# A change to a kernel

A Trainium2 kernel in Tile for eight cores. Each change is traced through the code before it is run; then its result is given, and at the end why.

## The inputs

From the reference program:

~~~python
kernel_name = 'mk_adj_preln_d4_adj_128_52b722'
~~~

The reference program's inputs, by name, type and shape, before any split over the cores:

~~~text
x: bfloat16 [3327, 128]
adj: bfloat16 [3327, 3327]
L0_gnn_Wq: bfloat16 [1024, 128]
L0_gnn_Wk: bfloat16 [1024, 128]
L0_gnn_Wv: bfloat16 [1024, 128]
L0_gnn_Wo: bfloat16 [128, 1024]
L1_gnn_embed: bfloat16 [128, 128]
L1_gnn_layer: bfloat16 [256, 128]
L1_gnn_embed_bias: bfloat16 [128]
L1_gnn_layer_bias: bfloat16 [128]
L2_gnn_weight: bfloat16 [128, 128]
L2_gnn_bias: bfloat16 [128]
L3_gnn_W_in: bfloat16 [128, 128]
L3_gnn_W_out: bfloat16 [128, 128]
~~~

## The kernel

This version passes the check below. Parts that the changes do not touch are left out, as marked.

~~~python
import math
import concourse.bass as bass
from concourse import mybir
from concourse.masks import make_identity
BF = mybir.dt.bfloat16
FP = mybir.dt.float32
A = mybir.AluOpType
F = mybir.ActivationFunctionType
AX = mybir.AxisListType
N = 3327
NB = 416
MT = 26
RL = 448
HS = 16
BLK = [(512 * i, 512) for i in range(6)] + [(3072, 256)]
GT = RL * 128 + 3328
SCALE = 128 ** -0.5
QK_BOUND = 20.0
ADJ_BOUND = 20.0
ROW_BOUND = 10.0
H1 = 1.0 - 34 * 2.0 ** -24
HA = 1.0 - 4 * 2.0 ** -24
LOGS = "natural_log_exp_and_others"
def input_shard_spec():
    return {}
def kernel(tc, ins, outs):
# ... lines 27 to 29 left out
    def pool(name, bufs, **kw):
        cm = tc.tile_pool(name=name, bufs=bufs, **kw)
        return cm, cm.__enter__()
# ... lines 33 to 37 left out
    accs = [psA.tile([128, 512], FP, name=f"acc{i}") for i in range(2)]
    par = [0]
    qpl, kpl = (dram.tile([8, GT], BF, name=n) for n in ("qpl", "kpl"))
    vfl = dram.tile([GT * 8], BF, name="vfl")
    exo = dram.tile([8, 16, 128], FP, name="exo")
    opl = dram.tile([9, 53376], FP, name="opl")
    edr = [dram.tile([8, 128, MT * w // 8], BF, name=f"edr{b}") for b, (_, w) in enumerate(BLK)]
    def S3(dt=FP):
        if dt == FP:
            return psS.tile([128, 3, 512], FP, name="S")
        return psS.tile([128, 3, 1024], BF, name="S")
    def aux(dt=FP):
        t = accs[1 - par[0]]
        return t[:] if dt == FP else t[:].bitcast(BF)
    cur = {}
# ... lines 53 to 59 left out
    ident = const.tile([128, 128], BF, name="ident")
    WoT = const.tile([128, 8, 128], BF, name="WoT")
    xo = const.tile([104, 4, 128], BF, name="xo")
    x1 = const.tile([104, 4, 128], FP, name="x1")
    mhalf = const.tile([128, 4], FP, name="mhalf")
    att_cm, att = pool("att", 1)
    V_sb = att.tile([128, HS, MT, 9], BF, name="V_sb")
# ... lines 67 to 72 left out
    def eprep_load(b, eng=nc.sync):
        n0, w = BLK[b]
        r = w // 8
        an = esp.tile([64, 3328], BF, name="an52", bufs=1)
# ... lines 77 to 85 left out
    def eprep_part(b, t0, t1):
        r = BLK[b][1] // 8
        st = {}
        def tr(i0, i1):
            if i0 == t0:
                st["ps"] = aux(BF)
                if t0 == 0:
                    mine[b] = esp.tile([128, MT, r], BF, name="mine")
            av = an52[b][:].rearrange("n (p t) -> n t p", t=MT)
            for i in range(i0, i1):
                nc.tensor.transpose(st["ps"][:, r * (i - t0):r * (i - t0) + r], av[:r, i, :], ident[:r, :r])
        def ex():
            nc.scalar.activation(mine[b][:, t0:t1, :].rearrange("p t n -> p (t n)"), st["ps"][:, :(t1 - t0) * r], F.Exp, scale=2.0)
        return [lambda i=i: tr(i, min(i + 3, t1)) for i in range(t0, t1, 3)] + [ex]
    def bcast(parts):
        with tc.collective(replica_groups=[list(range(8))], shared_outs=[p[0] for p in parts], sems=len(parts)) as cc:
            for p, recv in zip(parts, cc.sems):
                inc = cc.remote_dma_broadcast_einops(p[1], p[2], remote_sem=recv, repeat=p[3])
                cc.wait_inc(recv, inc if isinstance(inc, int) else 16, acquire=[p[0]])
    def flat(m):
        return m.rearrange("p t n -> p (t n)")
    def eprep_send(b):
        bcast([(edr[b][:], edr[b][:], flat(mine[b][:]), "R p f -> S R p f")])
    def next_head():
        bcast([(exo[:], exo[:], cur["ob0"][:16, 0:128], "R p f -> S R p f")])
        nc.sync.dma_start(out=opl[:, 53232:53360], in_=exo[bass.ds(nc.s_assert_within(pid + 1 - is7, 0, 7), 1), 0:9, :].rearrange("a h n -> (a h) n"))
    def new_E(b):
        r = BLK[b][1] // 8
        return ebp.tile([128, 8 * MT * 64], BF, name="E")[:, :8 * MT * r].rearrange("p (r t n) -> p r t n", r=8, t=MT)
    def load_E(b):
        E = new_E(b)
        nc.sync.dma_start(out=E.rearrange("p r t n -> p r (t n)"), in_=edr[b][:, :, :].rearrange("r p f -> p r f"))
        return E
    def load_heads(s):
        K = kq.tile([128, 3328], BF, name="K")
        Q = kq.tile([128, 3328], BF, name="Q")
        nc.vector.memset(K[:, 3327:3328], 0.0)
        nc.vector.memset(Q[:, 3327:3328], 0.0)
        Vr = kq.tile([128, 4, MT * 8], BF, name="Vr")
# ... lines 125 to 134 left out
    with tc.tile_pool(name="pro", bufs=1) as pro, tc.tile_pool(name="pro2", bufs=3) as pro2, tc.tile_pool(name="pro3", bufs=6) as pro3:
        xr = pro.tile([112, 4, 128], BF, name="xr")
# ... lines 137 to 139 left out
        for wname in ("L0_gnn_Wk", "L0_gnn_Wq", "L0_gnn_Wv"):
            wn[wname] = pro2.tile([128, 8, 128], BF, name="wn")
# ... lines 142 to 146 left out
        WN = ("L0_gnn_Wk", "L0_gnn_Wq", "L0_gnn_Wv")
# ... lines 148 to 151 left out
        z = pro.tile([128, 256], BF, name="z")
# ... lines 153 to 155 left out
        for wi, wname in enumerate(WN):
            wt = pro.tile([128, 1024], BF, name=wname + "T")
# ... lines 158 to 169 left out
        hT = pro.tile([128, 4, 112], BF, name="hT")
        def make_hT(a0, a1):
            ps = aux(BF)
            for a in range(a0, a1):
                nc.tensor.transpose(ps[:, a * 112:a * 112 + 112], hb[:, a, :], ident[:112, :112])
            nc.vector.tensor_copy(hT[:, a0:a1, :].rearrange("p a r -> p (a r)"), ps[:, 112 * a0:112 * a1])
        make_hT(0, 1)
        E = new_E(0)
        m0 = mine[0]
        bcast([(E[:, :, 0:7, :], E[:, :, 0:7, :].rearrange("p r t n -> p r (t n)"), flat(m0[:, 0:7, :]), "R p f -> S p R f")])
        def store_nat(wi, a, nat):
            r0 = 112 * a if a < 3 else loc3
            if wi < 2:
                dst = (kpl, qpl)[wi]
                nc.sync.dma_start(out=dst[:, bass.ds(r0 * 128, 112 * 128)].rearrange("h (r w) -> r h w", w=128), in_=nat[:].rearrange("p (h w) -> p h w", h=8))
            else:
                nc.sync.dma_start(out=vfl[bass.ds(r0 * 1024, 112 * 1024)].rearrange("(r f) -> r f", f=1024), in_=nat[:])
        for wi, wname in enumerate(WN):
# ... lines 188 to 190 left out
            nat = pro3.tile([112, 1024], BF, name="nat")
# ... lines 192 to 195 left out
            store_nat(wi, 0, nat)
        layernorm_relu(nc, pro, xr[:], 112, "p1", mhalf, range(1, 4), hb)
        par[0] = 0
        make_hT(1, 4)
# ... lines 200 to 207 left out
        KQ = load_heads(0)
        natq = {}
        def project_steps(a):
            steps = []
            for wi, wname in enumerate(WN):
                for hf in range(2):
                    def mm(wi=wi, wname=wname, hf=hf):
                        p = aux()
                        if hf == 0:
                            natq[wi] = pro3.tile([112, 1024], BF, name="nat")
                        nc.tensor.matmul(p[:112, :], hT[:, a, :], wT[wname][:, 512 * hf:512 * hf + 512], start=True, stop=True)
                        nc.vector.tensor_copy(natq[wi][:, 512 * hf:512 * hf + 512], p[:112, :])
                        if hf == 1:
                            store_nat(wi, a, natq[wi])
                    steps.append([mm, lambda: None, lambda: None])
            return steps
        def zero_tails():
            for dst in (qpl, kpl):
                nc.sync.dma_start(out=dst[:, 416 * 128:].rearrange("h (p f) -> p h f", p=29), in_=z[:29, None, :].broadcast_to([29, 8, 256]))
            for i in range(2):
                nc.sync.dma_start(out=vfl[416 * 1024 + i * 29696:416 * 1024 + (i + 1) * 29696].rearrange("(p f) -> p f", f=256), in_=z[:116, :])
        nblk = len(BLK)
        blocks = [(s, b) for s in range(4) for b in range(nblk)]
        cur.update({"E": {}, "KQ": {}, "fill": [], "batch": []})
        def put_ob(rows, w, stores):
            ob = obp.tile([128, 512], FP, name="ob")
            nc.vector.tensor_copy(ob[:rows, :w], accs[par[0]][:rows, :w])
            for dst, src in stores:
                cur["dma"] = nc.sync.dma_start(out=dst, in_=ob[src])
            return ob
        def block_groups(k):
            s, b = blocks[k]
            n0, w = BLK[b]
            r = w // 8
            acc = accs[k % 2]
            tw_ = 512 // w
            units = [(tp, h) for tp in range(MT // tw_) for h in range(4)]
            G = (len(units) + 2) // 3
            def make(gi):
                grp = units[3 * gi:3 * gi + 3]
                L = len(grp)
                g = {}
                def qk():
                    K, Q = cur["KQ"][s]
                    Kv = K[:].rearrange("e (p t) -> e t p", t=MT)
                    S = g["S"] = S3()
                    for j in range(tw_):
                        for i, (tp, h) in enumerate(grp):
                            nc.tensor.matmul(S[:, i, w * j:w * j + w], Kv[32 * h:32 * h + 8, tw_ * tp + j, :], Q[32 * h:32 * h + 8, n0:n0 + w], start=True, stop=True)
                def soft():
                    E = cur["E"][k]
                    Pg = pb.tile([128, 3, 512], BF, name="Pg")
                    g["act"] = nc.scalar.activation(Pg[:, :L, :], g["S"][:, :L, :], F.Exp, scale=SCALE)
                    Pm = g["P"] = pb.tile([128, 3, 512], BF, name="Pm")
                    a = 0
                    while a < L:
                        tp = grp[a][0]
                        e = a
                        while e < L and grp[e][0] == tp:
                            e += 1
                        for j in range(tw_):
                            nc.vector.tensor_tensor(
                                Pm[:, a:e, w * j:w * j + w].rearrange("p k (r n) -> p k r n", n=r), Pg[:, a:e, w * j:w * j + w].rearrange("p k (r n) -> p k r n", n=r),
                                E[:, None, :, tw_ * tp + j, :].broadcast_to([128, e - a, 8, r]), A.mult)
                        a = e
                def pv():
                    for j in range(tw_):
                        for i, (tp, h) in enumerate(grp):
                            t = tw_ * tp + j
                            nc.tensor.matmul(acc[32 * h:32 * h + 9, :w], V_sb[:, 4 * s + h, t, :], g["P"][:, i, w * j:w * j + w], start=(t == 0), stop=(t == MT - 1), tile_position=(0, 32 * h))
                    if gi == G - 1:
                        nn = min(w, N - n0)
                        ob = put_ob(128, w, [(opl[:, 3327 * (4 * s + h) + n0:3327 * (4 * s + h) + n0 + nn], (slice(32 * h, 32 * h + 9), slice(0, nn))) for h in range(4)])
                        if k == 0:
                            cur["ob0"] = ob
                g.update(qk=qk, soft=soft, pv=pv, k=k, left=G - 1 - gi, first=gi == 0)
                return g
            return [make(gi) for gi in range(G)]
        def run_fill(left):
            batch = cur["batch"]
            if not batch and cur["fill"]:
                if callable(cur["fill"][0]):
                    cur["fill"].pop(0)()
                    return
                if len(cur["fill"][0]) <= left:
                    batch = cur["batch"] = list(cur["fill"].pop(0))
            if batch:
                batch.pop(0)()
        def begin_block(k):
            if k >= nblk - 1 and k + 1 < len(blocks):
                cur["E"][k + 1] = load_E(blocks[k + 1][1])
        pend = []
        def run_blocks(ks, fills, drain):
            def do_pv():
                g = pend.pop(0)
                par[0] = g["k"] % 2
                if g["first"]:
                    assert not cur["batch"], g["k"]
                    cur["fill"][:0] = fills(g["k"])
                g["pv"]()
                run_fill(g["left"])
            for k in ks:
                groups = block_groups(k)
                begin_block(k)
                for g in groups:
                    g["qk"]()
                    g["soft"]()
                    if k == 0 and g["first"]:
                        after_first(g["act"])
                    cur["act"] = g.get("act")
                    pend.append(g)
# ... lines 319 to 323 left out
        NOP = [lambda: None]
        def store_E(b):
            nc.sync.dma_start(out=edr[b][:, :, :].rearrange("r p f -> p r f"), in_=cur["E"][b].rearrange("p r t n -> p r (t n)"))
        def send_direct(b):
            E = cur["E"][b]
            bcast([(E, E.rearrange("p r t n -> p r (t n)"), flat(mine[b][:]), "R p f -> S p R f")])
# ... lines 330 to 332 left out
        def fetch(b):
            cur["E"][b] = load_E(b)
        def after_first(inst):
            with tc.issue_after(inst.ins):
                late_part[-1]()
            E = cur["E"][0][:, :, 7:26, :]
            bcast([(E, E.rearrange("p r t n -> p r (t n)"), flat(m0[:, 7:26, :]), "R p f -> S p R f")])
        def epr(b):
            return [eprep_part(b, 0, 13) + NOP * 2, eprep_part(b, 13, 26) + NOP]
        def make_table(b, first=False):
            h0, h1 = epr(b)
            return [h0, h1] + ([lambda: send_direct(b)] if b == 1 else [lambda: eprep_send(b)]) + ([lambda: eprep_load(b + 1)] if b + 1 < nblk else []) + ([lambda: fetch(b)] if b > 1 else [])
# ... lines 345 to 348 left out
        def fills0(k):
            return side if k == 0 else [next_head] if k == 1 else []
# ... lines 351 to 355 left out
    adjT = late.tile([104, 32, NB], BF, name="adjT")
    adjc = late.tile([104, 32, NB], BF, name="adjc")
    ans = {}
    def own_rows(a):
        an = late.tile([128, 3584], BF, name="an")
        nc.vector.memset(an[:104, 3327:3328], 0.0)
        if a < 3:
            nc.sync.dma_start(out=an[:104, :N], in_=adj[bass.ds(pid * 416 + 104 * a, 104), :])
        else:
            nc.sync.dma_start(out=an[:103, :N], in_=adj[bass.ds(pid * 416 + 312, 103), :])
            nc.sync.dma_start(out=an[103:104, :N], in_=adj[bass.ds(lastrow, 1), :])
        ans[a] = an
    def adjT_piece(a, q):
        st = {}
        def tr(i):
            if i == 0:
                st["ps"] = aux(BF)
            nc.tensor.transpose(st["ps"][:104, 104 * i:104 * i + 104], ans[a][:104, (q + i) * 104:(q + i) * 104 + 104], ident[:104, :104])
            if i == 7:
                nc.vector.tensor_copy(adjT[:, q:q + 8, 104 * a:104 * a + 104], st["ps"][:104, :832].rearrange("p (q n) -> p q n", q=8))
        return [lambda i=i: tr(i) for i in range(8)]
    def load_adjc():
        nc.gpsimd.memset(adjc[:, 31, :], 0.0)
        fl = ins["adj"][:, :].flatten()
        win = fl[bass.ds(pid * 416, 3326 * N)].rearrange("(m q) -> m q", q=N)
        nc.sync.dma_start(out=adjc[:, 0:31, :], in_=win[0:3224, 0:416].rearrange("(q p) n -> p q n", p=104))
        nc.sync.dma_start(out=adjc[:102, 31, :], in_=win[3224:3326, 0:416])
        nc.sync.dma_start(out=adjc[102:103, 31, 0:415], in_=fl[bass.ds(pid * 416 + 3326 * N, 415)][None, :])
    def load_wo():
        wo = late.tile([128, 128, 8], BF, name="wo", tag="wo")
        nc.sync.dma_start(out=wo[:], in_=ins["L0_gnn_Wo"][:, :].rearrange("o (w h) -> o w h", h=8))
        for a in range(3):
            nc.sync.dma_start(out=xo[:, a, :], in_=x[bass.ds(pid * 416 + 104 * a, 104), :])
        nc.sync.dma_start(out=xo[:103, 3, :], in_=x[bass.ds(pid * 416 + 312, 103), :])
        nc.sync.dma_start(out=xo[103:104, 3, :], in_=x[bass.ds(lastrow, 1), :])
        wobox[0] = wo
    wobox = [None]
    def wo_steps():
        st = {}
        def tr(h):
            if h == 0:
                st["ps"] = aux(BF)
            nc.tensor.transpose(st["ps"][:, h * 128:h * 128 + 128], wobox[0][:, :, h], ident[:])
            if h == 7:
                nc.vector.tensor_copy(WoT[:].rearrange("p h w -> p (h w)"), st["ps"])
        return [lambda h=h: tr(h) for h in range(8)]
    lost = {}
    def l0_read(a):
        on = late.tile([104, 9, 128], FP, name="on", tag="on")
        nc.sync.dma_start(out=on[:], in_=opl[:, bass.ds(pid * 16 + 104 * a * 128, 104 * 128)].rearrange("h (p w) -> p h w", w=128))
        rden = late.tile([104, 128], FP, name="rden")
        nc.vector.reciprocal(rden[:], on[:, 8, :])
        nn = late.tile([104, 8, 128], BF, name="nn")
        nc.vector.tensor_tensor(nn[:], on[:, 0:8, :], rden[:, None, :].broadcast_to([104, 8, 128]), A.mult)
        lost[a] = nn
    def l0_steps(a):
        st = {}
        def tr(h):
            if h == 0:
                st["ps"] = aux(BF)
            nc.tensor.transpose(st["ps"][:, 104 * h:104 * h + 104], lost[a][:, h, :], ident[:104, :104])
            if h == 7:
                st["OT"] = late.tile([128, 8, 104], BF, name="OT")
                nc.vector.tensor_copy(st["OT"][:].rearrange("p h r -> p (h r)"), st["ps"][:, :832])
        def mm(h):
            if h == 0:
                st["ps"] = aux()
            nc.tensor.matmul(st["ps"][:104, :128], st["OT"][:, h, :], WoT[:, h, :], start=(h == 0), stop=(h == 7))
            if h == 7:
                nc.vector.tensor_tensor(x1[:, a, :], xo[:, a, :], st["ps"][:104, :128], A.add)
        return [lambda h=h: tr(h) for h in range(8)] + [lambda h=h: mm(h) for h in range(8)]
    stats = late.tile([128, 4], BF, name="stats")
    nc.vector.memset(stats[:, 0:3], 0.0)
    nc.vector.memset(stats[:, 3:4], -1e30)
    rowmax = late.tile([104, 4], BF, name="rowmax")
    foldb = {}
    def new_fold():
        foldb[0] = late.tile([128, 2304], BF, name="fold", tag="on")
    planes = {}
    def fold_steps(P, src, w, dst):
        def halve(i):
            if i == 0:
                new_fold()
            fold = foldb[0]
            n = w >> (i + 1)
            a = src()[:P, 0:n] if i == 0 else fold[:P, 0:n]
            b = src()[:P, n:2 * n] if i == 0 else fold[:P, n:2 * n]
            if i == 0:
                bits = src()[:P, 0:w].bitcast(mybir.dt.int16)
                nc.vector.tensor_scalar(bits, bits, 0x7FFF, None, A.bitwise_and)
            nc.vector.tensor_tensor(fold[:P, 0:n], a, b, A.max)
        def last():
            nc.vector.tensor_reduce(dst, foldb[0][:P, 0:w >> 3], axis=AX.X, op=A.max)
        return [[lambda i=i: halve(i) for i in range(3)] + [last]]
    def row_steps(a):
        st = {}
        def first():
            new_fold()
            nc.vector.tensor_tensor(foldb[0][:104, 0:1664], ans[a][:104, 0:1664], ans[a][:104, 1663:3327], A.max)
        def halve(n):
            fold = foldb[0]
            nc.vector.tensor_tensor(fold[:104, 0:n], fold[:104, 0:n], fold[:104, n:2 * n], A.max)
        def last():
            nc.vector.tensor_reduce(rowmax[:, a:a + 1], foldb[0][:104, 0:208], axis=AX.X, op=A.max)
        return [[first, lambda: halve(832), lambda: halve(416), lambda: halve(208), last]]
    def load_plane(i):
        t = planes[i] = late.tile([128, 3584], BF, name="an")
        nc.sync.dma_start(out=t[:], in_=(qpl, kpl)[i][:, 0:RL * 128].rearrange("h (p f) -> h p f", p=16))
    stat8 = late.tile([128, 8, 4], BF, name="stat8")
    smax = late.tile([128, 4], BF, name="smax")
    sone = late.tile([1, 4], FP, name="sone")
    cmp = late.tile([1, 4], FP, name="cmp")
    flag = late.tile([1, 1], mybir.dt.int32, name="flag")
    def stat_local():
        nc.vector.tensor_reduce(stats[:104, 2:3], rowmax[:], axis=AX.X, op=A.max)
        nrow = late.tile([104, 4], BF, name="nrow")
        nc.vector.tensor_scalar(nrow[:], rowmax[:], -1.0, None, A.mult)
        nc.vector.tensor_reduce(stats[:104, 3:4], nrow[:], axis=AX.X, op=A.max)
    def stat_gather():
        bcast([(stat8[:], stat8[:], stats[:], "R p f -> S p R f")])
        nc.vector.tensor_reduce(smax[:], stat8[:].rearrange("p r c -> p c r"), axis=AX.X, op=A.max)
    def stat_flag():
        ps = aux(BF)
        for c in range(4):
            nc.tensor.transpose(ps[0:1, 128 * c:128 * c + 128], smax[:, c:c + 1], ident[:])
        nc.vector.tensor_reduce(sone[:], ps[0:1, 0:512].rearrange("p (c m) -> p c m", c=4), axis=AX.X, op=A.max)
        nc.vector.tensor_tensor(cmp[:, 0:1], sone[:, 0:1], sone[:, 1:2], A.mult)
        nc.vector.tensor_scalar(cmp[:, 0:1], cmp[:, 0:1], 8.0 * SCALE, QK_BOUND, A.mult, A.is_gt)
        nc.vector.tensor_scalar(cmp[:, 1:2], sone[:, 2:3], ADJ_BOUND, None, A.is_gt)
        nc.vector.tensor_scalar(cmp[:, 2:3], sone[:, 3:4], ROW_BOUND, None, A.is_gt)
        nc.vector.tensor_reduce(cmp[:, 3:4], cmp[:, 0:3], axis=AX.X, op=A.add)
        nc.vector.tensor_copy(flag[:], cmp[:, 3:4])
    tw = Tail(tc, ins, const)
    tw.mh = mhalf
    ones = late.tile([104, 1], BF, name="ones")
    nc.vector.memset(ones[:], 1.0)
    degs = [late.tile([104, 4], FP, name=f"deg{i}") for i in range(2)]
    def deg_steps(i, a):
        st = {}
        def mm(q0):
            if q0 == 0:
                st["ps"] = aux()
            for q in range(q0, q0 + 4):
                nc.tensor.matmul(st["ps"][:104, 0:1], (adjT, adjc)[i][:, q, 104 * a:104 * a + 104], ones[:], start=(q == 0), stop=(q == 31))
            if q0 == 28:
                nc.vector.tensor_copy(degs[i][:, a:a + 1], st["ps"][:104, 0:1])
        return [lambda q=q: mm(q) for q in range(0, 32, 4)] + NOP
    def deg_finish():
        tw.res = []
        for deg in degs:
            mk = tw.ts(deg, 0.0, None, A.is_gt)
            dg = tw.tt(tw.tt(deg, mk), tw.ts(mk, -1.0, 1.0, A.mult, A.add), A.add)
            tw.res.append(tw.rec(dg))
# ... lines 509 to 516 left out
    def later(fn):
        def go():
            with tc.issue_after(cur["dma"].ins):
                fn()
        return go
# ... lines 522 to 545 left out
    with tc.If(unsafe > 0):
        with tc.tile_pool(name="slow", bufs=1) as sp:
            def slow_tile(o, n0, K8, V1, dst):
                q8 = sp.tile([8, 128], BF, name="q8")
                nc.sync.dma_start(out=q8[:], in_=qpl[:, bass.ds(nc.s_assert_within(o + n0, 0, RL * 128), 128)])
                ad = sp.tile([128, 3328], BF, name="ad")
                nc.sync.dma_start(out=ad[:, :N], in_=adj[bass.ds(n0, 128), :])
                lg = sp.tile([128, 3328], FP, name="lg")
                for c0 in range(0, 7, 3):
                    S = S3()
# ... lines 556 to 561 left out
                mx = sp.tile([128, 1], FP, name="mx")
                nc.vector.tensor_reduce(mx[:], lg[:, :N], axis=AX.X, op=A.max)
                nc.vector.tensor_scalar(mx[:], mx[:], -2.0, None, A.mult)
                P = sp.tile([128, 3328], BF, name="P")
                nc.vector.memset(P[:, N:], 0.0)
                nc.scalar.activation(P[:, :N], lg[:, :N], F.Exp, bias=mx[:, 0:1], scale=2.0)
                PT = sp.tile([128, MT, 128], BF, name="PT")
# ... lines 569 to 576 left out
                ob = sp.tile([16, 128], FP, name="ob")
                nc.vector.tensor_copy(ob[:9, :], accs[0][:9, :128])
                nc.sync.dma_start(out=dst, in_=ob[:9, :])
            def slow_kv(o):
                K8 = sp.tile([8, 3328], BF, name="K8")
                nc.sync.dma_start(out=K8[:, :N], in_=kpl[:, bass.ds(o, N)])
                Vn = sp.tile([128, MT, 8], BF, name="Vn")
                nc.sync.dma_start(out=Vn[:], in_=vfl[bass.ds(o * 8, 3328 * 8)].rearrange("(t p e) -> p t e", p=128, e=8))
                V1 = sp.tile([128, MT, 9], BF, name="V1")
                nc.vector.memset(V1[:, :, 8:9], 1.0)
                nc.vector.tensor_copy(V1[:, :, 0:8], Vn[:])
                return K8, V1
            with tc.For_i(0, 16) as j:
                o = nc.s_assert_within(off0 + j * 3327, 0, 112 + 15 * 3327)
                K8, V1 = slow_kv(o)
                with tc.For_i(0, MT) as t:
                    n0 = nc.s_assert_within(t * 128 - ((t + 7) >> 5), 0, 3199)
                    slow_tile(o, n0, K8, V1, opl[:, bass.ds(nc.s_assert_within(j * 3327 + n0, 0, 53104), 128)])
            o = off0 + 16 * 3327
            K8, V1 = slow_kv(o)
            slow_tile(o, 0, K8, V1, opl[:, 16 * 3327:16 * 3327 + 128])
            for a in range(3):
                l0_read(a)
                for fn in l0_steps(a):
                    fn()
    def l0_tail():
        on = late.tile([104, 9, 128], FP, name="on", tag="on")
        src = opl[:, bass.ds(pid * 16 + 312 * 128, 104 * 128)].rearrange("h (p w) -> p h w", w=128)
        nc.sync.dma_start(out=on[:, 4:9, :], in_=src[:, 4:9, :])
        nc.scalar.dma_start(out=on[:, 0:4, :], in_=src[:, 0:4, :])
        nn = late.tile([104, 8, 128], BF, name="nn")
        OT = late.tile([128, 8, 104], BF, name="OT")
        S = S3()
        rden = late.tile([104, 128], FP, name="rden")
        nc.scalar.activation(rden[:], on[:, 8, :], F.Ln)
        nc.scalar.activation(rden[:], rden[:], F.Exp, scale=-1.0)
        for i in (1, 0):
            nc.vector.tensor_tensor(nn[:, 4 * i:4 * i + 4, :], on[:, 4 * i:4 * i + 4, :], rden[:, None, :].broadcast_to([104, 4, 128]), A.mult)
            ps = accs[i][:].bitcast(BF)
            for h in range(4):
                nc.tensor.transpose(ps[:, 104 * h:104 * h + 104], nn[:, 4 * i + h, :], ident[:104, :104])
            dst = OT[:, 4 * i:4 * i + 4, :].rearrange("p h r -> p (h r)")
            if i:
                nc.scalar.copy(dst, ps[:, :416])
            else:
                nc.vector.tensor_copy(dst, ps[:, :416])
            for h in range(4 * i, 4 * i + 4):
                nc.tensor.matmul(S[:104, 0, :128], OT[:, h, :], WoT[:, h, :], start=(h == 4), stop=(h == 3))
        nc.vector.tensor_tensor(x1[:, 3, :], xo[:, 3, :], S[:104, 0, :128], A.add)
    tw.run(out, S3, accs, ident, mhalf, x1, adjT, adjc, l0_tail)
    for cm in (late_cm, psA_cm, psS_cm, const_cm, dram_cm):
        cm.__exit__(None, None, None)
def layernorm_relu(nc, pool, xin, P, tag, mhalf, sel=range(4), h=None):
    a0, a1 = sel[0], sel[-1] + 1
    st = pool.tile([P, 4, 6], FP, name=tag + "st")
    ag = pool.tile([P, 4, 2], FP, name=tag + "ag")
    for a in sel:
        nc.vector.bn_stats(st[:, a, :], xin[:, a, :])
    for a in sel:
        nc.vector.bn_aggr(ag[:, a, :], st[:, a:a + 1, :])
    ve = pool.tile([P, 4], FP, name=tag + "ve")
    nc.vector.tensor_scalar(ve[:, a0:a1], ag[:, a0:a1, 1], 1e-5, None, A.add)
    rstd = pool.tile([P, 4], FP, name=tag + "rstd")
    nc.gpsimd.tensor_tensor(rstd[:, a0:a1], ve[:, a0:a1], mhalf[:P, a0:a1], A.pow)
    y = pool.tile([P, 4, 128], FP, name=tag + "y")
    for a in sel:
        nc.vector.tensor_scalar(y[:, a, :], xin[:, a, :], ag[:, a, 0:1], rstd[:, a:a + 1], A.subtract, A.mult)
    if h is None:
        h = pool.tile([P, 4, 128], BF, name=tag + "h")
    nc.vector.tensor_scalar(h[:, a0:a1, :], y[:, a0:a1, :], 0.0, None, A.max)
    return h
class Tail:
    P = 104
    MN = 1.0 - 0.004
    def __init__(self, tc, ins, const):
        self.tc, self.nc, self.ins, self.const = tc, tc.nc, ins, const
        self.pool = const
        self.uid = 0
    def sm(self):
        self.uid += 1
        return self.pool.tile([self.P, 4], FP, name=f"s_{self.uid}")
    def big(self, n, d=FP, w=128):
        self.uid += 1
        return self.pool.tile([self.P, 4, w], d, name=f"{n}_{self.uid}", tag=f"big_{n}")
    def ts(self, a, s1, s2, o0, o1=None):
        r = self.sm()
        if o1 is None:
            self.nc.vector.tensor_scalar(r[:], a[:], s1, None, o0)
        else:
            self.nc.vector.tensor_scalar(r[:], a[:], s1, s2, o0, o1)
        return r
    def tt(self, a, b, o=A.mult):
        r = self.sm()
        self.nc.vector.tensor_tensor(r[:], a[:], b[:], o)
        return r
    def stt(self, a, s, b, o0, o1):
        r = self.sm()
        self.nc.vector.scalar_tensor_tensor(r[:], a[:], s, b, o0, o1)
        return r
    def rec(self, a):
        r = self.sm()
        self.nc.vector.reciprocal(r[:], a[:])
        return r
    def bc(self, s):
        return s[:, :, None].broadcast_to([self.P, 4, 128])
    def b4(self, b):
        return b[:self.P, None, :].broadcast_to([self.P, 4, 128])
    def y4(self, y):
        return y[:self.P, 0:1].broadcast_to([self.P, 4])
    def rnorm(self, ss, floor):
        c = self.ts(ss, floor, None, A.max)
        r = self.sm()
        self.nc.gpsimd.tensor_tensor(r[:], c[:], self.mh[:self.P, :], A.pow)
        return r, self.tt(c, r)
    def act(self, v, f, **kw):
        r = self.sm()
        self.last = self.nc.scalar.activation(r[:], v[:], f, **kw)
        return r
    def preload_tanh(self, after):
        d = self.sm()
        self.nc.scalar.activation(d[:, 0:1], after[:self.P, 3:4], F.Tanh, bias=1.0, scale=0.0)
    def preload_logs(self):
        with self.tc.issue_after(self.last.ins):
            self.nc.scalar.preload_act_table_set(LOGS)
    SMALL = 1e-6
    def artanh2(self, c, cc, om):
        lc = self.act(c, F.Ln)
        lcc = self.act(cc, F.Ln)
        m = self.act(om, F.Ln)
        self.last_m = self.last
        n = self.act(lcc, F.Exp, scale=0.5)
        r = self.act(lc, F.Exp, scale=-0.5)
        p = self.act(n, F.Ln, bias=1.0)
        return self.stt(p, 2.0, m[:], A.mult, A.subtract), r
    def artanh2_sq(self, ss, hi2):
        c = self.ts(ss, self.SMALL, None, A.max)
        cc = self.ts(ss, self.SMALL, hi2, A.max, A.min)
        om = self.ts(cc, -1.0, 1.0, A.mult, A.add)
        l, r = self.artanh2(c, cc, om)
        return self.stt(l, 0.5, r[:], A.mult, A.mult)
    def artanh2_om(self, om, hi2):
        cr = self.ts(om, -1.0, 1.0, A.mult, A.add)
        omc = self.ts(om, 1.0 - hi2, 1.0 - self.SMALL, A.max, A.min)
        c = self.ts(cr, self.SMALL, None, A.max)
        cc = self.ts(cr, self.SMALL, hi2, A.max, A.min)
        l, r = self.artanh2(c, cc, omc)
        return self.stt(l, 0.5, r[:], A.mult, A.mult)
    def hyper(self, o, ss, mul, b1, eps, top=None):
        y2, omy = b1
        with self.tc.issue_after(self.last.ins), self.tc.issue_after(self.last_m.ins):
            self.preload_tanh(ss)
        r, n = self.rnorm(ss, 1e-30)
        db = self.sm()
        self.nc.vector.tensor_tensor(db[:], o[:, :, 128], o[:, :, 129], A.add)
        th = self.act(self.tt(mul, n), F.Tanh)
        self.preload_logs()
        if top is not None:
            th = self.ts(th, top, None, A.min)
        gm = self.tt(th, r)
        x2 = self.tt(th, th)
        t = self.stt(gm, 2.0, db[:], A.mult, A.mult)
        d = self.stt(x2, y2[:self.P, 0:1], t[:], A.mult, A.add)
        rd = self.rec(self.ts(d, 1.0, eps, A.add, A.max))
        cB = self.ts(x2, -1.0, 1.0, A.mult, A.add)
        cA = self.stt(t, 1.0, self.y4(y2), A.add, A.add)
        k = self.tt(cA, gm)
        c2 = self.tt(cB, rd)
        om = self.ts(c2, omy[:self.P, 0:1], None, A.mult)
        c1 = self.tt(k, rd)
        return c1, c2, om
    def layernorm_relu(self, x, h, sel=range(4)):
        nc, P = self.nc, self.P
        self.uid += 1
        a0, a1 = sel[0], sel[-1] + 1
        st = self.pool.tile([P, 4, 6], FP, name=f"lnst{self.uid}")
        ag = self.pool.tile([P, 4, 2], FP, name=f"lnag{self.uid}")
        rl = self.big(f"lnrl{len(sel)}")
        for a in sel:
            nc.vector.bn_stats(st[:, a, :], x[:, a, :])
        for a in sel:
            nc.vector.bn_aggr(ag[:, a, :], st[:, a:a + 1, :])
        lv = self.sm()
        rstd = self.sm()
        nc.scalar.activation(lv[:, a0:a1], ag[:, a0:a1, 1], F.Ln, bias=self.eps5[:P, 0:1])
        nc.scalar.activation(rstd[:, a0:a1], lv[:, a0:a1], F.Exp, scale=-0.5)
        for a in sorted(sel, key=lambda a: (a % 2, a)):
            nc.vector.tensor_scalar(rl[:, a, :], x[:, a, :], ag[:, a, 0:1], 0.0, A.subtract, A.max)
        for a in sel:
            if a < 2:
                nc.vector.tensor_scalar(h[:, a, :], rl[:, a, :], rstd[:, a:a + 1], None, A.mult)
            else:
                nc.scalar.mul(h[:, a, :], rl[:, a, :], rstd[:, a:a + 1])
    def sumsq(self, a, r=None, sel=range(4)):
        r = self.sm() if r is None else r
        w = self.big("sqw")
        for i in sel:
            self.nc.scalar.activation(w[:, i, :], a[:, i, 0:128], F.Square, accum_out=r[:, i:i + 1])
        return r
    def lincomb(self, dst, o, c1, b, c2, plus=None):
        nc, P = self.nc, self.P
        t2 = self.big("lc2")
        if plus is None:
            nc.vector.tensor_tensor(t2[:], self.b4(b), self.bc(c2), A.mult)
            for a in range(4):
                nc.vector.scalar_tensor_tensor(dst[:, a, :], o[:, a, 0:128], c1[:, a:a + 1], t2[:, a, :], A.mult, A.add)
            return
        for a in range(4):
            nc.scalar.mul(t2[:, a, :], b[:P, :], c2[:, a:a + 1])
        t3 = self.big("lc3")
        for a in range(4):
            nc.vector.scalar_tensor_tensor(t3[:, a, :], o[:, a, 0:128], c1[:, a:a + 1], plus[:, a, :], A.mult, A.add)
        for a in (0, 2):
            nc.vector.tensor_tensor(dst[:, a:a + 2, :], t2[:, a:a + 2, :], t3[:, a:a + 2, :], A.add)
    def load_weights(self):
        nc, const, P = self.nc, self.const, self.P
        def load_w(name, rows):
            t = const.tile([128, rows // 128, 128], BF, name=name + "sb")
            nc.sync.dma_start(out=t[:], in_=self.ins[name][:, :].rearrange("(a p) d -> p a d", p=128))
            return t
        self.emb = load_w("L1_gnn_embed", 128)
        self.lay = load_w("L1_gnn_layer", 256)
        self.w3i = load_w("L3_gnn_W_in", 128)
        self.w3o = load_w("L3_gnn_W_out", 128)
        self.w2n = load_w("L2_gnn_weight", 128)
        self.b16 = {}
        for name in ("L1_gnn_embed_bias", "L1_gnn_layer_bias", "L2_gnn_bias"):
            self.b16[name] = const.tile([128, 128], BF, name=name + "b16")
            nc.sync.dma_start(out=self.b16[name][:], in_=self.ins[name][None, :].broadcast_to([128, 128]))
    def weights(self, aux, ident, mhalf):
        nc, const, P = self.nc, self.const, self.P
        self.mh = mhalf
        self.pool = const
        self.ones1 = const.tile([128, 1], BF, name="ones1")
        nc.vector.memset(self.ones1[:], 1.0)
        self.eps5 = const.tile([128, 1], FP, name="eps5")
        nc.vector.memset(self.eps5[:], 1e-5)
        self.w2T = const.tile([128, 130], BF, name="w2T")
# ... lines 814 to 816 left out
        self.rows = {}
    def bias_row(self, name):
        b = self.const.tile([128, 128], FP, name=name + "b")
        self.nc.vector.tensor_copy(b[:], self.b16[name][:])
        self.rows[name] = b, self.sq_row(b, name)
    def with_dot(self, w, b, name, dst=None):
        nc = self.nc
        if dst is None:
            dst = self.const.tile([128, 130], BF, name=name)
            nc.vector.tensor_copy(dst[:, 0:128], w)
        t = self.const.tile([128, 128], FP, name="sqrow")
        nc.vector.tensor_tensor(t[:], w, b, A.mult)
        d = self.const.tile([128, 1], FP, name=name + "d")
        nc.vector.tensor_reduce(d[:], t[:], axis=AX.X, op=A.add)
        nc.vector.tensor_copy(dst[:, 128:129], d[:])
        nc.vector.tensor_tensor(dst[:, 129:130], d[:], dst[:, 128:129], A.subtract)
        return dst
    def weight_steps(self, aux, ident, mhalf):
        def layer(i):
            self.layd = self.layd + [self.with_dot(self.lay[:, i, :], self.rows["L1_gnn_layer_bias"][0][:], f"layd{i}")]
        def embed():
            self.layd = []
            self.embd = self.with_dot(self.emb[:, 0, :], self.rows["L1_gnn_embed_bias"][0][:], "embd")
            self.be, self.be1 = self.rows["L1_gnn_embed_bias"]
            self.bl, self.bl1 = self.rows["L1_gnn_layer_bias"]
        return ([lambda: self.weights(aux, ident, mhalf)] + [lambda name=name: self.bias_row(name) for name in ("L1_gnn_embed_bias", "L1_gnn_layer_bias", "L2_gnn_bias")]
                + [embed, lambda: layer(0), lambda: layer(1)])
    def hyper_bias(self):
        nc, tp = self.nc, self.pool
        b2, (b22, _) = self.rows["L2_gnn_bias"]
        c, r, n, bs = (tp.tile([128, 1], FP, name="hyb" + k) for k in "crnb")
        nc.vector.tensor_scalar(c[:], b22[:], 1e-30, None, A.max)
# ... lines 849 to 852 left out
        self.hb = tp.tile([128, 128], FP, name="hb")
# ... lines 854 to 856 left out
    def sq_row(self, b, name):
        w = self.const.tile([128, 128], FP, name="sqrow")
        self.nc.vector.tensor_tensor(w[:], b[:], b[:], A.mult)
        y2 = self.const.tile([128, 1], FP, name=name + "y2")
        self.nc.vector.tensor_reduce(y2[:], w[:], axis=AX.X, op=A.add)
        omy = self.const.tile([128, 1], FP, name=name + "om")
        self.nc.vector.tensor_scalar(omy[:], y2[:], -1.0, 1.0, A.mult, A.add)
        return y2, omy
    def run(self, out, S3, accs, ident, mhalf, x1, adjT, adjc, l0_tail):
        with self.tc.tile_pool(name="tail", bufs=1, reuse_waits="tile") as tp:
            self.pool = tp
            self.run_(out, S3, accs, ident, mhalf, x1, adjT, adjc, l0_tail, tp)
    def run_(self, out, S3, accs, ident, mhalf, x1, adjT, adjc, l0_tail, tp):
        nc, tc, P = self.nc, self.tc, self.P
        tt, ts, stt, rec, bc = self.tt, self.ts, self.stt, self.rec, self.bc
        def sl(o, a):
            return o[:P, a // 2, 130 * (a % 2):130 * (a % 2) + 130]
        def transpose4(src, t, sel=range(4)):
            S = S3(BF)
            for half in range(2):
# ... lines 877 to 879 left out
                for c in cs:
                    nc.tensor.transpose(S[:, half, 104 * c:104 * c + 104], src[:, 2 * half + c, :], ident[:P, :P])
                dst = t[:, 2 * half + cs[0]:2 * half + cs[-1] + 1, :].rearrange("p a r -> p (a r)")
                ps = S[:, half, 104 * cs[0]:104 * cs[-1] + 104]
                if half:
                    nc.scalar.copy(dst, ps)
                else:
                    nc.vector.tensor_copy(dst, ps)
        def project(hT, w, f, sel=range(4)):
            S = S3()
            for a in sel:
                nc.tensor.matmul(sl(S, a), hT[:, a, :], w[:], start=True, stop=True)
            for half in range(2):
                c = [a for a in sel if a // 2 == half]
                if not c:
                    continue
                ps = S[:P, half, 130 * (c[0] % 2):130 * (c[-1] % 2) + 130].rearrange("p (c d) -> p c d", d=130)
                if half:
                    nc.scalar.copy(f[:, c[0]:c[-1] + 1, :], ps)
                else:
                    nc.vector.tensor_copy(f[:, c[0]:c[-1] + 1, :], ps)
        def hid(name):
            return tp.tile([P, 4, 128], BF, name=name), tp.tile([128, 4, 104], BF, name=name + "T")
        def gather(mine, name):
            every = tp.tile([P, 8, 512], BF, name="every" + name)
            with tc.collective(replica_groups=[list(range(8))], shared_outs=[every[:]], sems=1) as cc:
                (recv,) = cc.sems
                cc.remote_dma_broadcast_einops(every[:], mine[:].rearrange("p a d -> p (a d)"), remote_sem=recv, repeat="R p f -> S p R f")
                cc.wait_inc(recv, 16, acquire=[every[:]])
            return every
        def adj_mul(every, lhs, S=None):
            ps = (S3() if S is None else S)[:, 0, :NB]
            for q in range(32):
                nc.tensor.matmul(ps, every[:, q // 4, (q % 4) * 128:(q % 4) * 128 + 128], lhs[:, q, :], start=(q == 0), stop=(q == 31))
            return ps
        def col_sums(sqs):
            ps = accs[1][:P, 0:4 * len(sqs)]
            for i, sq in enumerate(sqs):
                for a in range(4):
                    nc.tensor.matmul(ps[:, 4 * i + a:4 * i + a + 1], sq[:, 104 * a:104 * a + 104], self.ones1[:], start=True, stop=True)
            return ps
        res = self.res
        h0, h0T = hid("h0")
        of = self.big("of", w=130)
        ss0, sso = self.sm(), self.sm()
        for sel in (range(3), range(3, 4)):
            self.layernorm_relu(x1, h0, sel)
            transpose4(h0, h0T, sel)
            self.sumsq(h0, ss0, sel)
            project(h0T, self.embd, of, sel)
            self.sumsq(of, sso, sel)
            if sel[0] == 0:
                l0_tail()
        mul = self.artanh2_sq(ss0, H1)
        c1, c2, om = self.hyper(of, sso, mul, self.be1, 1e-7)
        a2 = self.artanh2_om(om, H1)
        hh = self.big("hh")
        self.lincomb(hh, of, c1, self.be, c2)
        t1 = self.big("t1", BF)
        last = nc.vector.tensor_tensor(t1[:], hh[:], bc(a2), A.mult)
        ev = gather(t1, "1")
        with tc.issue_after(last.ins), tc.issue_after(self.last.ins):
            self.preload_tanh(a2)
            self.hyper_bias()
            o1 = self.big("o1", w=130)
            project(h0T, self.layd[0], o1)
        su = adj_mul(ev, adjT)
        sq = tp.tile([128, NB], BF, name="sq0")
        nc.scalar.square(sq[:], su)
        uT = tp.tile([128, NB], BF, name="uTb")
        nc.vector.tensor_copy(uT[:], su)
        ss3 = col_sums([sq])
        o2 = S3()
        for a in range(4):
            nc.tensor.matmul(sl(o2, a), uT[:, 104 * a:104 * a + 104], self.layd[1][:], start=True, stop=True)
        r3, n3 = self.rnorm(ss3, 1e-14)
        th3 = self.act(n3, F.Tanh)
        self.preload_logs()
        g3 = tt(th3, r3)
        mul = self.artanh2_sq(tt(ss0, tt(th3, th3), A.add), H1)
        oc = self.big("oc", w=130)
        for a in range(4):
            nc.vector.scalar_tensor_tensor(oc[:, a, :], sl(o2, a), g3[:, a:a + 1], o1[:, a, :], A.mult, A.add)
        c1, c2, _ = self.hyper(oc, self.sumsq(oc), mul, self.bl1, 1e-7)
        x2 = tp.tile([P, 4, 128], FP, name="x2")
        self.lincomb(x2, oc, c1, self.bl, c2, x1)
        h2, h2T = hid("h2")
        self.layernorm_relu(x2, h2)
# ... lines 968 to 970 left out
        project(h2T, self.w2T, of)
        mul = self.artanh2_sq(ssx, HA)
        c1, c2, om = self.hyper(of, self.sumsq(of), mul, self.hb1, 1e-15, self.MN)
        a2 = self.artanh2_om(om, self.MN * self.MN)
        hh = self.big("hh")
        self.lincomb(hh, of, c1, self.hb, c2)
        t2 = self.big("t1", BF)
        nc.vector.tensor_tensor(t2[:], hh[:], bc(a2), A.mult)
        ev = gather(t2, "2")
        su = adj_mul(ev, adjT)
        sq = tp.tile([128, NB], BF, name="sq0")
        nc.scalar.square(sq[:], su)
        ruT = tp.tile([128, NB], BF, name="uTb")
        nc.vector.tensor_scalar(ruT[:], su, 0.0, None, A.max)
        sqr = tp.tile([128, NB], BF, name="sq1")
        nc.vector.tensor_tensor(sqr[:], ruT[:], ruT[:], A.mult)
        ss = col_sums([sq, sqr])
        c = tp.tile([P, 8], FP, name="cl2")
        nc.vector.tensor_scalar(c[:], ss, 1e-30, None, A.max)
        lg = tp.tile([P, 8], FP, name="lg2")
        nc.scalar.activation(lg[:], c[:], F.Ln)
        r = tp.tile([P, 8], FP, name="r2")
        nc.scalar.activation(r[:], lg[:], F.Exp, scale=-0.5)
        self.preload_tanh(r)
        n = tp.tile([P, 8], FP, name="n2")
        nc.vector.tensor_tensor(n[:], c[:], r[:], A.mult)
        cu = stt(n[:, 0:4], math.atanh(self.MN), r[:, 0:4], A.min, A.mult)
        thr = self.act(tt(cu, n[:, 4:8]), F.Tanh)
        self.preload_logs()
        kc = stt(thr, self.MN, r[:, 4:8], A.min, A.mult)
        ps = accs[0][:].bitcast(BF)
        for a in range(4):
            nc.tensor.transpose(ps[:P, 128 * a:128 * a + 128], ruT[:, 104 * a:104 * a + 104], ident[:])
        x3 = tp.tile([P, 4, 128], FP, name="x3")
        for a in range(4):
            nc.vector.scalar_tensor_tensor(x3[:, a, :], ps[:P, 128 * a:128 * a + 128], kc[:, a:a + 1], x2[:, a, :], A.mult, A.add)
        h3 = tp.tile([P, 4, 128], BF, name="h3")
        self.layernorm_relu(x3, h3)
        ev = gather(h3, "3")
        Ss = [S3(), S3()]
        sums = [adj_mul(ev, lhs, S) for lhs, S in ((adjT, Ss[0]), (adjc, Ss[1]))]
        xf = x3
        for i, (w, rd) in enumerate(((self.w3i, res[0]), (self.w3o, res[1]))):
            uT = tp.tile([128, NB], BF, name=f"uT{i}")
            nc.vector.tensor_copy(uT[:, 0:208], sums[i][:, 0:208])
            nc.scalar.copy(uT[:, 208:416], sums[i][:, 208:416])
            xn_ = tp.tile([P, 4, 128], FP if i == 0 else BF, name=f"xf{i}")
            for a in range(4):
                o = Ss[i][:P, 1 + a, 0:128] if a < 2 else accs[a - 2][:P, 0:128]
                nc.tensor.matmul(o, uT[:, 104 * a:104 * a + 104], w[:, 0, :], start=True, stop=True)
                nc.vector.scalar_tensor_tensor(xn_[:, a, :], o, rd[:, a:a + 1], xf[:, a, :], A.mult, A.add)
            xf = xn_
        ev = gather(xf, "4")
        e4 = ev[:].rearrange("p r (a d) -> p (r a) d", a=4)
        nc.sync.dma_start(out=out[0:1664, :].rearrange("(g p) d -> p g d", p=104), in_=e4[:, 0:16, :])
        nc.scalar.dma_start(out=out[1664:3224, :].rearrange("(g p) d -> p g d", p=104), in_=e4[:, 16:31, :])
        nc.sync.dma_start(out=out[3224:3327, :], in_=e4[:103, 31, :])
~~~

## The check

Each version is built for the chip and then run in the instruction-level simulator with its race detector on. The run must end, and the outputs must be finite and agree with the reference within bounds. A version can fail by a data race, a semaphore race, a deadlock, NaN or inf, wrong values, a read of memory that it has not written, or a refusal by the build. The simulator fills memory that was never written with NaN and refuses most reads of bytes that still belong to an earlier tile. Tile gives a tile its slot at its first write; tiles of one tag take their slots in the order in which the code first writes them, while other ready work may be reordered; a deadlock over slots is found when the kernel is built. The race detector takes semaphore waits and drains, with what follows from them, as order. Queue order serves between TensorE's matmuls and transposes, except in the row-tile case below; on another engine it does not order a compute instruction's write after an earlier compute instruction's read, whatever the distance. It also counts as data races, when nothing orders them, two engines on one PSUM bank and 32-partition quadrant, reads included; two matmuls from different row tiles of one tiling mode into one bank and quadrant; and two Pool instructions in which different Q7 cores both read or both write the same 16 partitions, the cores being counted from each operand's start partition. A wait on an engine's compute instruction covers its earlier compute instructions. Most reads of SBUF or PSUM bytes last written under another tensor's name are refused, padding included.

## Change 1, to the kernel above

~~~diff
--- before.py
+++ after.py
@@ -229,11 +229,15 @@
         nblk = len(BLK)
         blocks = [(s, b) for s in range(4) for b in range(nblk)]
         cur.update({"E": {}, "KQ": {}, "fill": [], "batch": []})
-        def put_ob(rows, w, stores):
+        def put_ob(rows, w, stores, last=False):
             ob = obp.tile([128, 512], FP, name="ob")
             nc.vector.tensor_copy(ob[:rows, :w], accs[par[0]][:rows, :w])
-            for dst, src in stores:
-                cur["dma"] = nc.sync.dma_start(out=dst, in_=ob[src])
+            for i, (dst, src) in enumerate(stores):
+                if last and i % 2:
+                    with tc.issue_after(cur["act"].ins):
+                        nc.scalar.dma_start(out=dst, in_=ob[src])
+                else:
+                    cur["dma"] = nc.sync.dma_start(out=dst, in_=ob[src])
             return ob
         def block_groups(k):
             s, b = blocks[k]
@@ -277,7 +281,7 @@
                             nc.tensor.matmul(acc[32 * h:32 * h + 9, :w], V_sb[:, 4 * s + h, t, :], g["P"][:, i, w * j:w * j + w], start=(t == 0), stop=(t == MT - 1), tile_position=(0, 32 * h))
                     if gi == G - 1:
                         nn = min(w, N - n0)
-                        ob = put_ob(128, w, [(opl[:, 3327 * (4 * s + h) + n0:3327 * (4 * s + h) + n0 + nn], (slice(32 * h, 32 * h + 9), slice(0, nn))) for h in range(4)])
+                        ob = put_ob(128, w, [(opl[:, 3327 * (4 * s + h) + n0:3327 * (4 * s + h) + n0 + nn], (slice(32 * h, 32 * h + 9), slice(0, nn))) for h in range(4)], k == len(blocks) - 1)
                         if k == 0:
                             cur["ob0"] = ob
                 g.update(qk=qk, soft=soft, pv=pv, k=k, left=G - 1 - gi, first=gi == 0)
@@ -623,7 +627,7 @@
             for h in range(4 * i, 4 * i + 4):
                 nc.tensor.matmul(S[:104, 0, :128], OT[:, h, :], WoT[:, h, :], start=(h == 4), stop=(h == 3))
         nc.vector.tensor_tensor(x1[:, 3, :], xo[:, 3, :], S[:104, 0, :128], A.add)
-    tw.run(out, S3, accs, ident, mhalf, x1, adjT, adjc, l0_tail)
+    tw.run(out, S3, accs, ident, mhalf, x1, adjT, adjc, l0_tail, WoT[:, 0:4, :])
     for cm in (late_cm, psA_cm, psS_cm, const_cm, dram_cm):
         cm.__exit__(None, None, None)
 def layernorm_relu(nc, pool, xin, P, tag, mhalf, sel=range(4), h=None):
@@ -862,11 +866,11 @@
         omy = self.const.tile([128, 1], FP, name=name + "om")
         self.nc.vector.tensor_scalar(omy[:], y2[:], -1.0, 1.0, A.mult, A.add)
         return y2, omy
-    def run(self, out, S3, accs, ident, mhalf, x1, adjT, adjc, l0_tail):
+    def run(self, out, S3, accs, ident, mhalf, x1, adjT, adjc, l0_tail, busy):
         with self.tc.tile_pool(name="tail", bufs=1, reuse_waits="tile") as tp:
             self.pool = tp
-            self.run_(out, S3, accs, ident, mhalf, x1, adjT, adjc, l0_tail, tp)
-    def run_(self, out, S3, accs, ident, mhalf, x1, adjT, adjc, l0_tail, tp):
+            self.run_(out, S3, accs, ident, mhalf, x1, adjT, adjc, l0_tail, busy, tp)
+    def run_(self, out, S3, accs, ident, mhalf, x1, adjT, adjc, l0_tail, busy, tp):
         nc, tc, P = self.nc, self.tc, self.P
         tt, ts, stt, rec, bc = self.tt, self.ts, self.stt, self.rec, self.bc
         def sl(o, a):
@@ -907,9 +911,15 @@
                 cc.remote_dma_broadcast_einops(every[:], mine[:].rearrange("p a d -> p (a d)"), remote_sem=recv, repeat="R p f -> S p R f")
                 cc.wait_inc(recv, 16, acquire=[every[:]])
             return every
-        def adj_mul(every, lhs, S=None):
+        def warm_up(after):
+            t = tp.tile([128, 32], BF, name="warm", bufs=3)
+            nc.vector.memset(t[:], 0.0)
+            nc.vector.tensor_copy(t[:P, 0:4], after[:, 0:4])
+            for _ in range(16):
+                nc.tensor.matmul(accs[0][:32, :], t[:], busy[:], start=True, stop=True)
+        def adj_mul(every, lhs, S=None, qs=range(32)):
             ps = (S3() if S is None else S)[:, 0, :NB]
-            for q in range(32):
+            for q in qs:
                 nc.tensor.matmul(ps, every[:, q // 4, (q % 4) * 128:(q % 4) * 128 + 128], lhs[:, q, :], start=(q == 0), stop=(q == 31))
             return ps
         def col_sums(sqs):
@@ -932,6 +942,7 @@
                 l0_tail()
         mul = self.artanh2_sq(ss0, H1)
         c1, c2, om = self.hyper(of, sso, mul, self.be1, 1e-7)
+        warm_up(c1)
         a2 = self.artanh2_om(om, H1)
         hh = self.big("hh")
         self.lincomb(hh, of, c1, self.be, c2)
@@ -971,6 +982,7 @@
         project(h2T, self.w2T, of)
         mul = self.artanh2_sq(ssx, HA)
         c1, c2, om = self.hyper(of, self.sumsq(of), mul, self.hb1, 1e-15, self.MN)
+        warm_up(c1)
         a2 = self.artanh2_om(om, self.MN * self.MN)
         hh = self.big("hh")
         self.lincomb(hh, of, c1, self.hb, c2)
@@ -1001,6 +1013,7 @@
         ps = accs[0][:].bitcast(BF)
         for a in range(4):
             nc.tensor.transpose(ps[:P, 128 * a:128 * a + 128], ruT[:, 104 * a:104 * a + 104], ident[:])
+        warm_up(kc)
         x3 = tp.tile([P, 4, 128], FP, name="x3")
         for a in range(4):
             nc.vector.scalar_tensor_tensor(x3[:, a, :], ps[:P, 128 * a:128 * a + 128], kc[:, a:a + 1], x2[:, a, :], A.mult, A.add)
@@ -1008,19 +1021,22 @@
         self.layernorm_relu(x3, h3)
         ev = gather(h3, "3")
         Ss = [S3(), S3()]
-        sums = [adj_mul(ev, lhs, S) for lhs, S in ((adjT, Ss[0]), (adjc, Ss[1]))]
-        xf = x3
-        for i, (w, rd) in enumerate(((self.w3i, res[0]), (self.w3o, res[1]))):
+        xf = [x3, tp.tile([P, 4, 128], FP, name="xf0"), tp.tile([P, 4, 128], BF, name="xf1")]
+        def message(i, w, rd):
             uT = tp.tile([128, NB], BF, name=f"uT{i}")
-            nc.vector.tensor_copy(uT[:, 0:208], sums[i][:, 0:208])
-            nc.scalar.copy(uT[:, 208:416], sums[i][:, 208:416])
-            xn_ = tp.tile([P, 4, 128], FP if i == 0 else BF, name=f"xf{i}")
+            nc.vector.tensor_copy(uT[:, 0:208], Ss[i][:, 0, 0:208])
+            nc.scalar.copy(uT[:, 208:416], Ss[i][:, 0, 208:416])
+            if i == 0:
+                adj_mul(ev, adjc, Ss[1], range(16))
             for a in range(4):
                 o = Ss[i][:P, 1 + a, 0:128] if a < 2 else accs[a - 2][:P, 0:128]
                 nc.tensor.matmul(o, uT[:, 104 * a:104 * a + 104], w[:, 0, :], start=True, stop=True)
-                nc.vector.scalar_tensor_tensor(xn_[:, a, :], o, rd[:, a:a + 1], xf[:, a, :], A.mult, A.add)
-            xf = xn_
-        ev = gather(xf, "4")
+                nc.vector.scalar_tensor_tensor(xf[i + 1][:, a, :], o, rd[:, a:a + 1], xf[i][:, a, :], A.mult, A.add)
+        adj_mul(ev, adjT, Ss[0])
+        message(0, self.w3i, res[0])
+        adj_mul(ev, adjc, Ss[1], range(16, 32))
+        message(1, self.w3o, res[1])
+        ev = gather(xf[2], "4")
         e4 = ev[:].rearrange("p r (a d) -> p (r a) d", a=4)
         nc.sync.dma_start(out=out[0:1664, :].rearrange("(g p) d -> p g d", p=104), in_=e4[:, 0:16, :])
         nc.scalar.dma_start(out=out[1664:3224, :].rearrange("(g p) d -> p g d", p=104), in_=e4[:, 16:31, :])
~~~

### Trace

1. The hunks in order.
 - `put_ob` gains `last`. For the last block, stores h=1 and h=3 go out on the scalar queue inside `tc.issue_after(cur["act"].ins)`. They touch `ob`, `opl`, `cur["dma"]`.
 - The call passes `k == len(blocks) - 1`.
 - `tw.run`, `run` and `run_` gain `busy = WoT[:, 0:4, :]`, [128, 4, 128] bf16.
 - New `warm_up(after)`: tag "warm", bufs=3, [128, 32] bf16; 16 matmuls into `accs[0][:32, :]`.
 - `adj_mul` gains `qs`.
 - `warm_up(c1)` is added after the first and the third `hyper` calls.
 - `warm_up(kc)` is added between the four transposes into `accs[0]` and the `x3` loop.
 - The last layer becomes `message(i, w, rd)`, with the `adjc` product split 0..15 and 16..31; `xf` becomes a list of three tiles.

2. `put_ob`. For k = 27, s=3 and b=6: n0=3072, w=256, nn = min(256, 255) = 255. Stores h=0 and h=2 go on sync; h=1 and h=3 go on scalar. Sources are `ob` partitions 32h..32h+8, and destinations are columns 3327*(12+h)+3072 onward, disjoint across h. Is `cur["act"]` set? `cur["act"] = g.get("act")` follows `g["soft"]()`, which assigns `g["act"]`; the last pv is run after at least one soft, so it is an activation on the same engine as the DMA. The part of `run_blocks` left out does not change that value's kind. `cur["dma"]` ends at h=2 and serves only as an anchor for `later`. The reads of `opl` in `l0_read` and `l0_tail` are accesses of the same tile, so their dependency covers both queues. A plain DMA from ACT is legal by the DMA page of the Trainium skill. This closes.

3. `warm_up` operands. `t` is [128, 32] bf16, memset whole, then `t[:P, 0:4]` is overwritten from a [104, 4] fp32 tile; rows 104..127 stay zero. Nothing is unwritten. `busy` is 4 x 128 = 512 contiguous bf16 columns, against 512 output columns, 2 KiB, one bank. K=128, M=32, output at partition 0. The moving operand is written with three dims and the output with two; element counts agree at 512, and the printed lines show no rule against that. `WoT` is written in `wo_steps` long before. Three calls take three slots of "warm", so no slot is reused.

4. First call, `warm_up(c1)` after `hyper(of, sso, ...)`. Who last used `accs[0]`? `l0_tail` with i=0: four transposes, then `nc.vector.tensor_copy(dst, ps[:, :416])`. That copy precedes in the code, so the new matmuls wait for it as writes after a read. Does anyone read `accs[0]` after it, expecting older bytes? `col_sums` uses `accs[1]`; `o2` is an S3 tile. The 16 matmuls each have start=True and share one bank on one engine with one tile position, so queue order serves. No later reader is harmed.

5. Second call, after the `hb1` hyper. `accs[0]` is next touched by `ps = accs[0][:].bitcast(BF)` and its four transposes, which write `ps[:P, 0:512]` anew. Those are TensorE writes after TensorE writes. The area read later, partitions 0..103, columns 0..511 in bf16, is fully rewritten by transposes that come after this call. Harmless.

6. Third call. The order of the code is:
 `nc.tensor.transpose(ps[:P, 128 * a:128 * a + 128], ruT[...], ident[:])` for a=0..3;
 `warm_up(kc)`;
 `scalar_tensor_tensor(x3[:, a, :], ps[:P, 128 * a:128 * a + 128], kc[:, a:a + 1], x2[:, a, :], ...)`.
 `ps` is a bitcast of `accs[0]`, the same tile that `warm_up` writes as `accs[0][:32, :]`. Transposes fill bytes 0..1023 on partitions 0..103. Each warm matmul writes bytes 0..2047 on partitions 0..31 with start=True, so the data there is overwritten and not added. Could the `x3` reads go first? They are later in the code and overlap the matmul output, so they depend on the sixteenth matmul. Dependencies order everything: no race, but the transposed `ru` is gone on partitions 0..31.

7. What do the reads then return? Output row m is column m of `t` transposed against `busy`. Rows 4..31: those columns of `t` are zero, so 0.0, and x3 = x2 there; finite but lacking the layer-2 term. Rows 0..3: row m holds sum over p of kc[p, m] * WoT[p, col], as fp32. The `ps` view is bf16, so columns 0..511 cover fp32 words 0..255, each split into a high half (plausible value) and a low half (the low 16 mantissa bits taken as a bf16).

8. Are those low halves harmless? A product of two bf16 values has up to 16 significant bits, and 104 products with different exponents are summed in fp32, so the low bits are well filled. There are 4 x 256 = 1024 low halves on a core. About one in 256 has exponent 0xFF, thus inf or NaN: about four per core, over eight cores with different `kc`. Many more have magnitudes above 1e19, whose squares overflow in `bn_stats`. Could `kc` be zero and spare this? `kc = stt(thr, self.MN, r[:, 4:8], A.min, A.mult)` is a tanh times an inverse norm, nonzero for rows with any positive entry.

9. Where it goes: `x3` rows 0..3 get inf/NaN; `layernorm_relu(x3, h3)` spreads it along the row, `gather(h3, "3")` to all cores, and `adj_mul` contracts over those partitions. `xf[0]` is `x3` as well, so the residual carries it straight into `out`.

10. Last layer. `adj_mul(ev, adjc, Ss[1], range(16))` starts at q=0 with start=True and leaves the group open in bank 0 of `Ss[1]`. The message-0 matmuls in between write `Ss[0]` banks 1, 2 and `accs[0]`, `accs[1]`; none is bank 0 of `Ss[1]`, so its has_written bits survive, the clear being limited to a bank as the PSUM page of the Trainium skill states. Then q=16..31 with stop at 31. `Ss[1]` bank 0 is read only in message 1, after the second half. Message 1 reuses `accs[0]`, `accs[1]` after message-0 reads, in tracked order. `xf[1]` is FP and `xf[2]` BF, as before. Sound.

11. Weighing. The overwrite of `accs[0]` by `warm_up(kc)` holds on every schedule, since it is ordered by dependencies. It makes partitions 4..31 wrong and partitions 0..3 read raw mantissa bits as bf16, where inf or NaN is nearly unavoidable. A merely finite error would need none of thousands of random halves to have an all-ones exponent. The remaining doubt is the three-dim moving operand at build. The forecast is non-finite values starting at `x3`.

Verdict before the run: it produces NaN or inf (chance of passing: 3 in 100).

### Result

The version produced NaN or inf.

~~~text
concourse.bass_interp.WorkerFailure: Worker process crashed during simulation: 1 (exit code 1), 2 (exit code 1), 3 (exit code 1), 4 (exit code 1), 5 (exit code 1), 6 (exit code 1), 7 (exit code 1), 8 (exit code 1)
Worker 1 raised bass_rust.NonfiniteError: acc0_113 has 3 nan elements, 0.022536057692307692%
(The other workers' errors are in this exception's `raised`, and on stderr.)
~~~

## Trying a fix

Steps 6 to 8 found it: `warm_up(kc)` overwrites the transposes in `accs[0]`. The message's `acc0_113` is that tile; 3 NaN at 0.022536% mean 13312 = 104 x 128 elements, one `ps[:P, 128 * a:128 * a + 128]` read. `accs[1]` holds nothing live at all three calls.

~~~diff
--- before.py
+++ after.py
@@ -917,5 +917,5 @@
             nc.vector.tensor_copy(t[:P, 0:4], after[:, 0:4])
             for _ in range(16):
-                nc.tensor.matmul(accs[0][:32, :], t[:], busy[:], start=True, stop=True)
+                nc.tensor.matmul(accs[1][:32, :], t[:], busy[:], start=True, stop=True)
         def adj_mul(every, lhs, S=None, qs=range(32)):
             ps = (S3() if S is None else S)[:, 0, :NB]
~~~

The transposes in `accs[0]` now stay intact until the `x3` reads. In `accs[1]`, `c` has consumed the third call's column sums before `kc` exists; after the earlier calls `col_sums` rewrites every column it reads with start=True. Row tile and start flags stay compatible, and no space is added. The unseen remainder is the split `adjc` product, whose open bank stays untouched, plus left-out lines and races reported only at the end. Chance of passing: 91 in 100.

The patched version passed the check.

The passing run confirms that moving the filler to `accs[1]` cures the fault, and that the split `adjc` product and the scalar-queue stores pass with it; the patched version was not run on a chip. Nothing of the change is given up: all three calls keep their 16 matmuls. "nothing live at all three calls" holds in the printed code; between the first two calls a few left-out lines went unread. No other printed place needs mending.

## Why change 1 failed

A matmul with start=True replaces what its output covers, and Tile orders accesses by the code without keeping older data for a later reader. The rule follows from the kernel's order of statements and the PSUM flags. Before the change nothing wrote `accs[0]` between the four transposes and the `x3` loop, so the order of the code alone protected them.

A chip would be harmed too: the code itself destroys 32 of the 104 rows before they are read (not run).

The trace in hindsight. Step 6 decided it: it saw that ordering does not save the data. Steps 7 and 8 gave the NaN by the mantissa halves; 4 x 256 = 1024 halves and about four hits recount correctly. One slip is in step 11, "non-finite values starting at `x3`": the message names the operand of that loop, so the stop comes before `x3` and the spread in step 9 is not reached. The patched version settles the doubt over the three-dim moving operand, and its pass bears out steps 2 and 10. Steps 4 and 5 judged calls on `accs[0]`, which the patched version no longer makes; that part of them rests on the code. Step 2 leans on `run_blocks`, partly left out.

To carry over. When filler matmuls are added that write a shared PSUM tile, list at each call site the tile's last write and its remaining reads, bitcast views included; dependency tracking orders an overwrite but does not keep the data.
